# Output bias folded into the output-projection accumulation; residual read straight from the loaded x buffer

A Trainium2 kernel in raw Bass, reviewed for correctness before it was run.

## The reference

~~~python
import numpy as np
import jax
import jax.numpy as jnp
def _softmax(x, axis=-1):
    return jax.nn.softmax(x, axis=axis)
def _gelu(x):
    return jax.nn.gelu(x, approximate=True)
def _silu(x):
    return jax.nn.silu(x)
def _sigmoid(x):
    return jax.nn.sigmoid(x)
def _layernorm(x, axis=-1, eps=1e-05):
    m = jnp.mean(x, axis=axis, keepdims=True)
    v = jnp.var(x, axis=axis, keepdims=True)
    return (x - m) / jnp.sqrt(v + eps)
def _scatter_add(tgt, idx, src, axis=0):
    return tgt.at[idx].add(src)
def _segment_sum(src, seg, n):
    return jax.ops.segment_sum(src, seg, n)
kernel_name = 'mk_adj_resnorm_d1_adj_r2_0924a8'
def setup_inputs(seed: int=0):
    np.random.seed(seed)
    _w = jnp.asarray
    def _rec_inputs():
        import jax
        import jax.numpy as jnp
        _gk = jax.random.key(seed)
        x = 7.22e-05 + 1 * jax.random.normal(jax.random.fold_in(_gk, 1), (64, 128, 512), jnp.float32)
        _w = (1.0 + jnp.arange(128, dtype=jnp.float32)) ** (-0.5)
        _w = _w / _w.mean()
        _pij = jnp.clip(0.125 * _w[:, None] * _w[None, :], 0.0, 1.0)
        _a = jax.random.uniform(jax.random.fold_in(_gk, 2), (64, 128, 128)) < _pij
        _a = jnp.logical_or(_a, jnp.eye(128, dtype=bool))
        adj = _a.astype(jnp.int32)
        return (x, adj)
    x, adj = _rec_inputs()
    def _L0_gnn_setup():
        import jax, jax.numpy as jnp
        import numpy as np
        import math
        D_MODEL = 512
        N_HEADS = 16
        D_HEAD = D_MODEL // N_HEADS
        B, S = (4, 1024)
        key = jax.random.key(seed)
        ks = jax.random.split(key, 10)
        x = jax.random.normal(ks[0], (B, S, D_MODEL), dtype=jnp.float32)
        mask = jax.random.randint(ks[1], (B, S, S), 0, 2, dtype=jnp.int32)
        eye = jnp.eye(S, dtype=jnp.int32)[None]
        mask = jnp.maximum(mask, eye)
        std = 1.0 / math.sqrt(D_MODEL)
        Wq = jax.random.normal(ks[2], (D_MODEL, D_MODEL), dtype=jnp.float32) * std
        Wk = jax.random.normal(ks[3], (D_MODEL, D_MODEL), dtype=jnp.float32) * std
        Wv = jax.random.normal(ks[4], (D_MODEL, D_MODEL), dtype=jnp.float32) * std
        Wo = jax.random.normal(ks[5], (D_MODEL, D_MODEL), dtype=jnp.float32) * std
        bq = jnp.zeros((D_MODEL,), dtype=jnp.float32)
        bk = jnp.zeros((D_MODEL,), dtype=jnp.float32)
        bv = jnp.zeros((D_MODEL,), dtype=jnp.float32)
        bo = jnp.zeros((D_MODEL,), dtype=jnp.float32)
        return {'x': x, 'mask': mask, 'Wq': Wq, 'bq': bq, 'Wk': Wk, 'bk': bk, 'Wv': Wv, 'bv': bv, 'Wo': Wo, 'bo': bo}
    _L0_gnn_all = _L0_gnn_setup()
    _L0_gnn_in = {k: v for k, v in _L0_gnn_all.items() if k in ('Wq', 'bq', 'Wk', 'bk', 'Wv', 'bv', 'Wo', 'bo')}
    del _L0_gnn_all
    return {'x': x, 'adj': adj, 'L0_gnn_Wq': _L0_gnn_in['Wq'], 'L0_gnn_bq': _L0_gnn_in['bq'], 'L0_gnn_Wk': _L0_gnn_in['Wk'], 'L0_gnn_bk': _L0_gnn_in['bk'], 'L0_gnn_Wv': _L0_gnn_in['Wv'], 'L0_gnn_bv': _L0_gnn_in['bv'], 'L0_gnn_Wo': _L0_gnn_in['Wo'], 'L0_gnn_bo': _L0_gnn_in['bo']}
def reference(x, adj, L0_gnn_Wq, L0_gnn_bq, L0_gnn_Wk, L0_gnn_bk, L0_gnn_Wv, L0_gnn_bv, L0_gnn_Wo, L0_gnn_bo):
    import jax
    import jax.numpy as jnp
    def _L0_gnn_ref(x, mask, Wq, bq, Wk, bk, Wv, bv, Wo, bo):
        import jax, jax.numpy as jnp
        import numpy as np
        import math
        D_MODEL = 512
        N_HEADS = 16
        D_HEAD = D_MODEL // N_HEADS
        B, S = (4, 1024)
        b, s, _ = x.shape
        scale = 1.0 / math.sqrt(D_HEAD)
        def heads(t):
            return t.reshape(b, s, N_HEADS, D_HEAD).transpose(0, 2, 1, 3)
        q = heads(x @ Wq + bq)
        k = heads(x @ Wk + bk)
        v = heads(x @ Wv + bv)
        scores = jnp.einsum('bhqd,bhkd->bhqk', q, k) * scale
        scores = jnp.where(mask[:, None] == 0, -jnp.inf, scores)
        attn = jax.nn.softmax(scores, axis=-1)
        out = jnp.einsum('bhqk,bhkd->bhqd', attn, v)
        out = out.transpose(0, 2, 1, 3).reshape(b, s, D_MODEL)
        return out @ Wo + bo
    x = _layernorm(x + _L0_gnn_ref(x, adj, L0_gnn_Wq, L0_gnn_bq, L0_gnn_Wk, L0_gnn_bk, L0_gnn_Wv, L0_gnn_bv, L0_gnn_Wo, L0_gnn_bo), axis=-1)
    return x
_drawn_inputs = setup_inputs
def setup_inputs(seed=0):
    import zlib
    import numpy as np
    out = dict(_drawn_inputs(seed))
    spreads = {'L0_gnn_bq': (0.0, 0.271),
     'L0_gnn_bk': (0.0, 0.8),
     'L0_gnn_bv': (0.0, 0.1),
     'L0_gnn_bo': (0.0, 0.1)}
    factors = {}
    for name, (base, spread) in spreads.items():
        noise = np.random.default_rng([zlib.crc32(name.encode()), seed]).standard_normal(out[name].shape)
        drawn = base * np.exp(spread * noise) if base else spread * noise
        out[name] = jnp.asarray(drawn.astype(out[name].dtype))
    for name, factor in factors.items():
        out[name] = (out[name] * factor).astype(out[name].dtype)
    return out
~~~

## The kernel before

This version passed the check below.

~~~python
import math
from contextlib import ExitStack
import concourse.bass as bass
from concourse import mybir
F32 = mybir.dt.float32
F16 = mybir.dt.float16
I32 = mybir.dt.int32
ALU = mybir.AluOpType
ACT = mybir.ActivationFunctionType
P = 128
HEADS = 16
UP = 16.0
P_UP = 1024.0
MASKED = -1e30
EPS = 1e-5
GB = 2
QUAD = 32
def build_program(nc, x_rows, x_cols, adj, w_dram, b_cols, bo, out):
    B, S, D = out.shape
    DH = D // HEADS
    KC = D // P
    HC = HEADS // KC
    NG = B // GB
    SLOTS = GB * KC
    TOK = GB * S
    HW = HC * S
    V_LO, V_HI, V_ONE = 0, DH, 2 * DH
    VC = 2 * DH + 1
    VS = 2 * DH + 2
    assert S == P and DH == QUAD and KC == 4 and GB == 2 and NG % 2 == 0 and NG >= 6
    EXP_SCALE = 1.0 / (UP * UP * math.sqrt(DH))
    LAST = NG - 1
    Q, K, V, Y = "q", "k", "v", "y"
    TASKS = ((Q, 0), (Q, 1), (K, 0), (K, 1), (Y, 0), (V, 0), (V, 1), (Y, 1))
    RANK = {(Q, 0): 0, (Q, 1): 1, (K, 0): 2, (K, 1): 3, (V, 0): 4, (V, 1): 5}
    N_SPLIT = len(RANK)
    NB = 2
    def unit(g, s):
        return g * SLOTS + s
    def split_no(g, kind, i):
        return g * N_SPLIT + RANK[kind, i]
    def bank_of(kind, i, prologue=False):
        if prologue:
            return RANK[kind, i] % NB
        return TASKS.index((kind, i)) % NB
    def x_half_no(g, h):
        return g * 2 + h
    def batch(g, b):
        return g * GB + b
    def dma_round(g, k):
        return (g // 2 if isinstance(g, int) else k) + 1
    def turn_round(g, s):
        return 2 * g + s // NT + 1
    NT = 4
    def wait(eng, sem, value):
        if not isinstance(value, int) or value > 0:
            eng.wait_ge(sem, value)
    def at_least(g, n):
        return not isinstance(g, int) or g >= n
    def has_next(g):
        return not isinstance(g, int) or g < LAST
    def has_x_next2(g):
        return not isinstance(g, int) or g < LAST - 1
    def back(g, s, lag):
        return (g, s - lag) if s >= lag else (g - 1, s - lag + SLOTS)
    def exists(g):
        return not isinstance(g, int) or g >= 0
    def all_groups(eng, group):
        group(0, 0, 0)
        group(1, 1, 0)
        with eng.Fori(1, NG // 2 - 1) as k:
            group(2 * k, 0, k)
            group(2 * k + 1, 1, k)
        group(NG - 2, 0, NG // 2 - 1)
        group(NG - 1, 1, NG // 2 - 1)
    with ExitStack() as ctx:
        def sb(name, shape, dt):
            return ctx.enter_context(nc.sbuf_tensor(name, shape, dt))
        def ps(name, shape, dt):
            return ctx.enter_context(nc.psum_tensor(name, shape, dt))
        def sem(name):
            return ctx.enter_context(nc.semaphore(name))
        w_land = [sb(f"w_land{i}", [P, KC, D], F32) for i in range(2)]
        w_hi = {n: sb(f"w{n}_hi", [P, KC, D], F16) for n in "qkvo"}
        w_lo = {n: sb(f"w{n}_lo", [P, KC, D], F16) for n in "qkvo"}
        b_raw = sb("b_raw", [P, 3, KC], F32)
        b_qk_up = sb("b_qk_up", [P, 2, KC], F32)
        b_v_wide = sb("b_v_wide", [P, KC, P], F32)
        b_out = sb("b_out", [P, D], F32)
        minus_half = sb("minus_half", [P, 1], F32)
        masked_out = sb("masked_out", [P, 1], F32)
        x_in = [sb(f"x_in{i}", [P, GB, D], F32) for i in range(2)]
        x_res = sb("x_res", [P, 2, GB, D], F32)
        w_raw = {"q": w_land[0], "k": w_land[1], "v": x_res[:].rearrange("p i b d -> p (i b) d"), "o": w_land[0]}
        adj_in = [sb(f"adj_in{i}", [P, GB, S], I32) for i in range(2)]
        mask = [sb(f"mask{i}", [P, GB, S], F32) for i in range(2)]
        xT_raw = sb("xT_raw", [P, KC, TOK], F32)
        xT_hi = [sb(f"xT_hi{i}", [P, KC, TOK], F16) for i in range(2)]
        xT_lo = [sb(f"xT_lo{i}", [P, KC, TOK], F16) for i in range(2)]
        part = {(n, h): [sb(f"{n}T_{h}{i}", [P, KC, TOK], F16) for i in range(2)] for n in "qk" for h in ("hi", "lo")}
        v_parts = [sb(f"v_parts{i}", [P, GB, HEADS, VS], F16) for i in range(2)]
        masked = [sb(f"masked{i}", [P, HC, S], F32) for i in range(2)]
        minus_max = [sb(f"minus_max{i}", [P, HC], F32) for i in range(2)]
        probs = [sb(f"probs{i}", [P, HW], F32) for i in range(2)]
        p_pair = [sb(f"p_pair{i}", [P, 2 * HW], F16) for i in range(2)]
        pT = [sb(f"pT{i}", [P, 2 * HC, S], F16) for i in range(NT)]
        attn_parts = [sb(f"attn_parts{i}", [P, HC, 2 * DH], F32) for i in range(2)]
        inv_sum = [sb(f"inv_sum{i}", [P, HC], F32) for i in range(2)]
        attn = [sb(f"attn{i}", [P, D], F32) for i in range(2)]
        a_pair = [sb(f"a_pair{i}", [P, 2 * D], F16) for i in range(2)]
        aT = [sb(f"aT{i}", [P, 2 * KC, S], F16) for i in range(2)]
        y = [sb(f"y{i}", [P, D], F32) for i in range(2)]
        stats = [sb(f"stats{i}", [P, 6], F32) for i in range(2)]
        moments = [sb(f"moments{i}", [P, 2], F32) for i in range(2)]
        minus_mean = [sb(f"minus_mean{i}", [P, 1], F32) for i in range(2)]
        var_eps = [sb(f"var_eps{i}", [P, 1], F32) for i in range(2)]
        inv_std = [sb(f"inv_std{i}", [P, 1], F32) for i in range(2)]
        score_ps = [ps(f"score_ps{j}", [P, HC, S], F32) for j in range(HC)]
        proj_ps = [ps(f"proj_ps{i}", [P, D], F32) for i in range(NB)]
        av_ps = [ps(f"av_ps{i}", [P, D], F32) for i in range(2)]
        b_out_ps = av_ps[1]
        av_view = [a[:, 0:HC * VS].rearrange("p (h c) -> p h c", h=HC) for a in av_ps]
        xT_loaded = sem("xT_loaded")
        x_loaded = [sem(f"x_loaded{i}") for i in range(2)]
        adj_loaded = [sem(f"adj_loaded{i}") for i in range(2)]
        w_loaded = {n: [sem(f"w{n}_loaded{c}") for c in range(KC if n == "q" else 1)] for n in "qkvo"}
        bias_loaded = sem("bias_loaded")
        bo_loaded = sem("bo_loaded")
        stored = [sem(f"stored{i}") for i in range(2)]
        p_turned = [sem(f"p_turned{i}") for i in range(NT)]
        a_turned = [sem(f"a_turned{i}") for i in range(2)]
        const_made = sem("const_made")
        ones_made = sem("ones_made")
        w_hi_made = sem("w_hi_made")
        w_lo_made = sem("w_lo_made")
        bias_made = sem("bias_made")
        b_out_mm = sem("b_out_mm")
        b_out_made = sem("b_out_made")
        split_mm = sem("split_mm")
        y_mm = sem("y_mm")
        score_done = sem("score_done")
        av_done = sem("av_done")
        x_hi_done = sem("x_hi_done")
        a_hi_done = sem("a_hi_done")
        split_hi = sem("split_hi")
        exp_done = sem("exp_done")
        p_hi_done = sem("p_hi_done")
        x_lo_done = sem("x_lo_done")
        a_lo_done = sem("a_lo_done")
        split_out = sem("split_out")
        mask_made = sem("mask_made")
        max_done = sem("max_done")
        p_lo_done = sem("p_lo_done")
        inv_done = sem("inv_done")
        norm_done = sem("norm_done")
        y_summed = sem("y_summed")
        stats_done = sem("stats_done")
        moments_done = sem("moments_done")
        attn_done = sem("attn_done")
        res_made = sem("res_made")
        ln_small = sem("ln_small")
        ln_done = sem("ln_done")
        vector_goes = sem("vector_goes")
        gpsimd_goes = sem("gpsimd_goes")
        sync_goes = sem("sync_goes")
        def low_part_x(eng, g, h, par):
            eng.wait_ge(x_hi_done, x_half_no(g, h) + 1)
            half = slice(h * KC // 2, (h + 1) * KC // 2)
            eng.tensor_tensor(xT_lo[par][:, half], xT_raw[:, half], xT_hi[par][:, half],
                              ALU.subtract).then_inc(x_lo_done, 1)
        block = ctx.enter_context(nc.Block())
        @block.sync
        def _(sp):
            def load_x(g, par):
                sp.dma_start(x_in[par][:], x_rows[g]).then_inc(x_loaded[par], 16)
            def load_xT(g):
                sp.dma_start(xT_raw[:], x_cols[g]).then_inc(xT_loaded, 16)
            def load_adj(g, par):
                sp.dma_start(adj_in[par][:], adj[g]).then_inc(adj_loaded[par], 16)
            def load_w(n):
                for c, loaded in enumerate(w_loaded[n]):
                    rows = slice(c, c + 1) if len(w_loaded[n]) > 1 else slice(0, KC)
                    sp.dma_start(w_raw[n][:, rows], w_dram["qkvo".index(n), :, rows]).then_inc(loaded, 16)
            def turn_probs(g, s):
                u = unit(g, s)
                sp.wait_ge(p_lo_done, u + 1)
                sp.sem_inc(sync_goes, 1)
                wait(sp, av_done, u - NT + 1)
                sp.sem_inc(sync_goes, 1)
                sp.dma_start_transpose(pT[s % NT][:], p_pair[s % 2][:]).then_inc(p_turned[s % NT], 16)
            def turn_attn(g, b):
                n = batch(g, b)
                sp.wait_ge(a_lo_done, n + 1)
                sp.sem_inc(sync_goes, 1)
                wait(sp, y_mm, n - 1)
                sp.sem_inc(sync_goes, 1)
                sp.dma_start_transpose(aT[b][:], a_pair[b][:]).then_inc(a_turned[b], 16)
            def store(g, b):
                sp.wait_ge(ln_done, batch(g, b) + 1)
                sp.dma_start(out[batch(g, b)], y[b][:]).then_inc(stored[b], 16)
            def group(g, par, k):
                nxt = 1 - par
                for s in range(SLOTS):
                    before, slot = back(g, s, 1)
                    if exists(before):
                        turn_probs(before, slot)
                    if s == 0 and has_next(g):
                        if at_least(g, 1):
                            sp.wait_ge(mask_made, g)
                        load_adj(g + 1, nxt)
                    if s == 0 and has_x_next2(g):
                        sp.wait_ge(x_lo_done, x_half_no(g + 2, 0))
                        load_xT(g + 2)
                    if s == 1 and at_least(g, 1):
                        if has_next(g):
                            sp.wait_ge(res_made, batch(g, 0))
                            load_x(g + 1, nxt)
                    if s == 2 and at_least(g, 1):
                        turn_attn(g - 1, 0)
                    if s == 2 and at_least(g, 2):
                        store(g - 2, 1)
                    if s == 5 and at_least(g, 1):
                        turn_attn(g - 1, 1)
                    if s == 7 and at_least(g, 1):
                        store(g - 1, 0)
            load_xT(0)
            load_w("q")
            sp.dma_start(b_raw[:], b_cols[:]).then_inc(bias_loaded, 16)
            load_w("k")
            load_w("v")
            sp.wait_ge(x_lo_done, 2)
            load_xT(1)
            load_adj(0, 0)
            sp.wait_ge(w_lo_made, KC)
            load_w("o")
            sp.dma_start(b_out[:], bo.partition_broadcast(P)).then_inc(bo_loaded, 16)
            load_x(0, 0)
            load_x(1, 1)
            all_groups(sp, group)
            turn_probs(LAST, SLOTS - 1)
            turn_attn(LAST, 0)
            store(LAST - 1, 1)
            turn_attn(LAST, 1)
            for b in range(GB):
                store(LAST, b)
            for b in range(GB):
                sp.wait_ge(stored[b], 16 * NG)
        @block.gpsimd
        def _(pool):
            def residual(g, b, par, k):
                pool.wait_ge(x_loaded[par], 16 * dma_round(g, k))
                if at_least(g, 2):
                    pool.wait_ge(y_summed, batch(g - 2, b) + 1)
                pool.tensor_tensor(x_res[:, par, b], x_in[par][:, b], b_out[:], ALU.add).then_inc(res_made, 1)
            def attn_sum(g, s):
                b, c = s // KC, s % KC
                pool.wait_ge(norm_done, unit(g, s) + 1)
                if c == 0 and at_least(g, 1):
                    pool.wait_ge(a_lo_done, batch(g - 1, b) + 1)
                pool.tensor_tensor(attn[b][:, c * P:(c + 1) * P].rearrange("p (h d) -> p h d", h=HC),
                                   attn_parts[s % 2][:, :, V_LO:V_LO + DH], attn_parts[s % 2][:, :, V_HI:V_HI + DH],
                                   ALU.add).then_inc(attn_done, 1)
            def normalize(g, b):
                n = batch(g, b)
                pool.wait_ge(moments_done, n + 1)
                pool.sem_inc(gpsimd_goes, 1)
                pool.tensor_scalar(minus_mean[b][:], moments[b][:, 0:1], -1.0, 0.0, ALU.mult,
                                   ALU.add).then_inc(ln_small, 1)
                pool.tensor_scalar(var_eps[b][:], moments[b][:, 1:2], 1.0, EPS, ALU.mult,
                                   ALU.add).then_inc(ln_small, 1)
                pool.wait_ge(ln_small, n * 3 + 2)
                pool.tensor_tensor(inv_std[b][:], var_eps[b][:], minus_half[:], ALU.pow).then_inc(ln_small, 1)
                pool.wait_ge(ln_small, n * 3 + 3)
                pool.sem_inc(gpsimd_goes, 1)
                pool.tensor_scalar(y[b][:], y[b][:], minus_mean[b][:], inv_std[b][:], ALU.add,
                                   ALU.mult).then_inc(ln_done, 1)
            def group(g, par, k):
                for s in range(SLOTS):
                    before, slot = back(g, s, 3)
                    if exists(before):
                        attn_sum(before, slot)
                    if s == 1 and at_least(g, 2):
                        normalize(g - 2, 1)
                    if s == 2:
                        if not at_least(g, 1):
                            pool.wait_ge(b_out_made, 1)
                        residual(g, 0, par, k)
                    if s == 4:
                        residual(g, 1, par, k)
                    if s in (3, 5) and has_x_next2(g):
                        low_part_x(pool, g + 2, (s - 3) // 2, par)
                    if s == 6 and at_least(g, 1):
                        normalize(g - 1, 0)
            pool.memset(minus_half[:], -0.5).then_inc(const_made, 1)
            pool.memset(masked_out[:], MASKED).then_inc(const_made, 1)
            pool.wait_ge(const_made, 2)
            all_groups(pool, group)
            attn_sum(LAST, SLOTS - 3)
            normalize(LAST - 1, 1)
            attn_sum(LAST, SLOTS - 2)
            attn_sum(LAST, SLOTS - 1)
            normalize(LAST, 0)
            normalize(LAST, 1)
        @block.scalar
        def _(act):
            def high_part_x(g, h, par):
                act.wait_ge(xT_loaded, 16 * (g + 1))
                if at_least(g, 2):
                    act.wait_ge(split_mm, split_no(g - 2, V, 1) + 1)
                half = slice(h * KC // 2, (h + 1) * KC // 2)
                act.activation(xT_hi[par][:, half], xT_raw[:, half], ACT.Copy).then_inc(x_hi_done, 1)
            def high_part_attn(g, b):
                n = batch(g, b)
                act.wait_ge(attn_done, unit(g, KC * (b + 1)))
                if at_least(g, 1):
                    act.wait_ge(a_turned[b], 16 * g)
                act.activation(a_pair[b][:, 0:D], attn[b][:], ACT.Copy, scale=UP).then_inc(a_hi_done, 1)
            def high_part_bank(g, kind, i, par, prologue=False):
                act.wait_ge(split_mm, split_no(g, kind, i) + 1)
                src = proj_ps[bank_of(kind, i, prologue)]
                if kind == V:
                    if at_least(g, 2):
                        act.wait_ge(av_done, unit(g - 1, 0))
                    act.activation(v_parts[par][:, i, :, V_HI:V_HI + DH], src[:].rearrange("p (h d) -> p h d", h=HEADS),
                                   ACT.Copy).then_inc(split_hi, 1)
                    return
                if at_least(g, 2):
                    act.wait_ge(score_done, unit(g - 1, 0))
                row = 0 if kind == Q else 1
                for c in range(2):
                    m = 2 * i + c
                    ins = act.activation(part[kind, "hi"][par][:, m, :], src[:, c * TOK:(c + 1) * TOK], ACT.Identity,
                                         bias=b_qk_up[:, row, m:m + 1])
                ins.then_inc(split_hi, 1)
            def exponentials(g, s):
                u = unit(g, s)
                act.wait_ge(max_done, u + 1)
                wait(act, p_lo_done, u - 1)
                for j in range(HC):
                    ins = act.activation(probs[s % 2][:, j * S:(j + 1) * S], masked[s % 2][:, j], ACT.Exp,
                                         bias=minus_max[s % 2][:, j:j + 1], scale=-1.0)
                ins.then_inc(exp_done, 1)
            def high_part_probs(g, s):
                act.wait_ge(exp_done, unit(g, s) + 1)
                before, slot = back(g, s, 2)
                if exists(before):
                    act.wait_ge(p_turned[slot % NT], 16 * turn_round(before, slot))
                act.activation(p_pair[s % 2][:, 0:HW], probs[s % 2][:], ACT.Copy, scale=P_UP).then_inc(p_hi_done, 1)
            def group(g, par, k):
                nxt = 1 - par
                for s in range(SLOTS):
                    if s > 0 and TASKS[s - 1][0] != Y and has_next(g):
                        high_part_bank(g + 1, *TASKS[s - 1], nxt)
                    exponentials(g, s)
                    high_part_probs(g, s)
                    if s == 3 and at_least(g, 1):
                        high_part_attn(g - 1, 1)
                    if s in (2, 4) and has_x_next2(g):
                        high_part_x(g + 2, (s - 2) // 2, par)
                    if s == 7:
                        high_part_attn(g, 0)
            for h in range(2):
                high_part_x(0, h, 0)
            act.wait_ge(ones_made, 2)
            for n in "qkvo":
                for c in range(KC):
                    if c < len(w_loaded[n]):
                        act.wait_ge(w_loaded[n][c], 16)
                    act.activation(w_hi[n][:, c], w_raw[n][:, c], ACT.Copy, scale=UP).then_inc(w_hi_made, 1)
                if n == "k":
                    act.wait_ge(bias_made, 1)
                    high_part_bank(0, Q, 0, 0, True)
                    high_part_bank(0, Q, 1, 0, True)
                if n == "v":
                    high_part_bank(0, K, 0, 0, True)
                    high_part_bank(0, K, 1, 0, True)
                    for h in range(2):
                        high_part_x(1, h, 1)
                    high_part_bank(0, V, 0, 0, True)
                    high_part_bank(0, V, 1, 0, True)
            all_groups(act, group)
            high_part_attn(LAST, 1)
        @block.vector
        def _(dve):
            def low_part_attn(g, b):
                dve.wait_ge(a_hi_done, batch(g, b) + 1)
                dve.scalar_tensor_tensor(out=a_pair[b][:, D:2 * D], in0=attn[b][:], scalar=UP, in1=a_pair[b][:, 0:D],
                                         op0=ALU.mult, op1=ALU.subtract).then_inc(a_lo_done, 1)
            def low_part_bank(g, kind, i, par, prologue=False):
                dve.wait_ge(split_hi, split_no(g, kind, i) + 1)
                src = proj_ps[bank_of(kind, i, prologue)]
                if kind == V:
                    dve.tensor_tensor(v_parts[par][:, i, :, V_LO:V_LO + DH],
                                      src[:].rearrange("p (h d) -> p h d", h=HEADS),
                                      v_parts[par][:, i, :, V_HI:V_HI + DH], ALU.subtract).then_inc(split_out, 1)
                    return
                row = 0 if kind == Q else 1
                for c in range(2):
                    m = 2 * i + c
                    ins = dve.scalar_tensor_tensor(out=part[kind, "lo"][par][:, m, :], in0=src[:, c * TOK:(c + 1) * TOK],
                                                   scalar=b_qk_up[:, row, m:m + 1], in1=part[kind, "hi"][par][:, m, :],
                                                   op0=ALU.add, op1=ALU.subtract)
                ins.then_inc(split_out, 1)
            def low_part_probs(g, s):
                dve.wait_ge(p_hi_done, unit(g, s) + 1)
                dve.scalar_tensor_tensor(out=p_pair[s % 2][:, HW:2 * HW], in0=probs[s % 2][:], scalar=P_UP,
                                         in1=p_pair[s % 2][:, 0:HW], op0=ALU.mult,
                                         op1=ALU.subtract).then_inc(p_lo_done, 1)
            def masked_max(g, s, par):
                u = unit(g, s)
                dve.wait_ge(score_done, u + 1)
                wait(dve, exp_done, u - 1)
                if s == 0:
                    dve.wait_ge(mask_made, g + 1)
                dve.sem_inc(vector_goes, 1)
                for j in range(HC):
                    ins = dve.tensor_tensor_reduce(masked[s % 2][:, j], score_ps[j][:, s % HC], mask[par][:, s // KC],
                                                   -EXP_SCALE, 3.0e38, ALU.add, ALU.min,
                                                   minus_max[s % 2][:, j:j + 1])
                ins.then_inc(max_done, 1)
            def head_norm(g, s):
                u = unit(g, s)
                dve.wait_ge(av_done, u + 1)
                dve.reciprocal(inv_sum[s % 2][:], av_view[s % 2][:, :, V_ONE]).then_inc(inv_done, 1)
                dve.wait_ge(inv_done, u + 1)
                wait(dve, attn_done, u - 1)
                dve.tensor_tensor(attn_parts[s % 2][:], av_view[s % 2][:, :, 0:2 * DH],
                                  inv_sum[s % 2][:].unsqueeze(2).to_broadcast([P, HC, 2 * DH]),
                                  ALU.mult).then_inc(norm_done, 1)
            def y_and_moments(g, b, par):
                n = batch(g, b)
                dve.wait_ge(y_mm, n + 1)
                dve.wait_ge(res_made, n + 1)
                if at_least(g, 1):
                    dve.wait_ge(stored[b], 16 * g)
                dve.scalar_tensor_tensor(out=y[b][:], in0=proj_ps[bank_of(Y, b)][:], scalar=1.0 / (UP * UP),
                                         in1=x_res[:, par, b], op0=ALU.mult, op1=ALU.add).then_inc(y_summed, 1)
                dve.wait_ge(y_summed, n + 1)
                dve.bn_stats(stats[b][:], y[b][:]).then_inc(stats_done, 1)
                dve.wait_ge(stats_done, n + 1)
                if at_least(g, 1):
                    dve.wait_ge(ln_done, batch(g - 1, b) + 1)
                dve.sem_inc(vector_goes, 1)
                dve.bn_aggr(moments[b][:], stats[b][:]).then_inc(moments_done, 1)
            def make_mask(g, par, k):
                dve.wait_ge(adj_loaded[par], 16 * dma_round(g, k))
                if at_least(g, 2):
                    dve.wait_ge(max_done, unit(g - 1, 0))
                dve.scalar_tensor_tensor(out=mask[par][:].rearrange("p b t -> p (b t)"),
                                         in0=adj_in[par][:].rearrange("p b t -> p (b t)"), scalar=0.0,
                                         in1=masked_out[:].to_broadcast([P, TOK]), op0=ALU.is_equal,
                                         op1=ALU.mult).then_inc(mask_made, 1)
            def group(g, par, k):
                nxt = 1 - par
                for s in range(SLOTS):
                    masked_max(g, s, par)
                    before, slot = back(g, s, 1)
                    if exists(before):
                        low_part_probs(before, slot)
                    if s > 0 and TASKS[s - 1][0] != Y and has_next(g):
                        low_part_bank(g + 1, *TASKS[s - 1], nxt)
                    before, slot = back(g, s, 3)
                    if exists(before):
                        head_norm(before, slot)
                    if s == 0 and at_least(g, 2):
                        y_and_moments(g - 2, 1, par)
                    if s == 1 and at_least(g, 1):
                        low_part_attn(g - 1, 0)
                    if s == 4 and at_least(g, 1):
                        low_part_attn(g - 1, 1)
                    if s == 5 and at_least(g, 1):
                        y_and_moments(g - 1, 0, nxt)
                    if s == 1 and not at_least(g, 1):
                        dve.wait_ge(b_out_mm, 1)
                        dve.wait_ge(bo_loaded, 16)
                        dve.tensor_tensor(b_out[:], b_out_ps[:], b_out[:], ALU.add).then_inc(b_out_made, 1)
                    if s == 7 and has_next(g):
                        make_mask(g + 1, nxt, k + par)
            for i in range(2):
                dve.memset(v_parts[i][:, :, :, V_ONE:VC], UP).then_inc(ones_made, 1)
            for h in range(2):
                low_part_x(dve, 0, h, 0)
            for i, n in enumerate("qkvo"):
                if n == "o":
                    dve.wait_ge(const_made, 2)
                    make_mask(0, 0, 0)
                for c in range(KC):
                    dve.wait_ge(w_hi_made, i * KC + c + 1)
                    dve.scalar_tensor_tensor(out=w_lo[n][:, c], in0=w_raw[n][:, c], scalar=UP, in1=w_hi[n][:, c],
                                             op0=ALU.mult, op1=ALU.subtract).then_inc(w_lo_made, 1)
                if n == "q":
                    dve.wait_ge(bias_loaded, 16)
                    dve.tensor_scalar(b_qk_up[:], b_raw[:, 0:2], UP, None, ALU.mult).then_inc(bias_made, 1)
                    dve.tensor_copy(b_v_wide[:], b_raw[:, 2].unsqueeze(2).to_broadcast([P, KC, P])).then_inc(bias_made, 1)
                if n == "k":
                    dve.wait_ge(bias_made, 1)
                    low_part_bank(0, Q, 0, 0, True)
                    low_part_bank(0, Q, 1, 0, True)
                if n == "v":
                    low_part_bank(0, K, 0, 0, True)
                    low_part_bank(0, K, 1, 0, True)
                    for h in range(2):
                        low_part_x(dve, 1, h, 1)
                    low_part_bank(0, V, 0, 0, True)
                    low_part_bank(0, V, 1, 0, True)
            all_groups(dve, group)
            low_part_probs(LAST, SLOTS - 1)
            head_norm(LAST, SLOTS - 3)
            y_and_moments(LAST - 1, 1, 1 - LAST % 2)
            low_part_attn(LAST, 0)
            head_norm(LAST, SLOTS - 2)
            head_norm(LAST, SLOTS - 1)
            low_part_attn(LAST, 1)
            y_and_moments(LAST, 0, LAST % 2)
            y_and_moments(LAST, 1, LAST % 2)
        @block.tensor
        def _(pe):
            def mm(dst, lhsT, rhs, first, last):
                return pe.matmul(dst, lhsT, rhs, start=first, stop=last)
            def weight_made(kind, ki):
                pe.wait_ge(w_lo_made, "qkvo".index(kind) * KC + ki + 1)
            def qk_bank(kind, half, dst, par, fresh):
                for c in range(2):
                    cols = slice((2 * half + c) * P, (2 * half + c + 1) * P)
                    o = dst[:, c * TOK:(c + 1) * TOK]
                    for ki in range(KC):
                        if fresh and c == 0:
                            weight_made(kind, ki)
                        hi, lo = w_hi[kind][:, ki, cols], w_lo[kind][:, ki, cols]
                        mm(o, hi, xT_hi[par][:, ki], ki == 0, False)
                        mm(o, hi, xT_lo[par][:, ki], False, False)
                        ins = mm(o, lo, xT_hi[par][:, ki], False, ki == KC - 1)
                return ins
            def v_bank(b, dst, par, fresh):
                toks = slice(b * S, (b + 1) * S)
                for ki in range(KC):
                    if fresh:
                        weight_made(V, ki)
                    mm(dst[:], xT_hi[par][:, ki, toks], w_hi[V][:, ki], ki == 0, False)
                    mm(dst[:], xT_hi[par][:, ki, toks], w_lo[V][:, ki], False, False)
                    ins = mm(dst[:], xT_lo[par][:, ki, toks], w_hi[V][:, ki], False, ki == KC - 1)
                return ins
            def split_bank(g, kind, i, par, fresh=False, prologue=False):
                dst = proj_ps[bank_of(kind, i, prologue)]
                if kind == V:
                    ins = v_bank(i, dst, par, fresh)
                else:
                    ins = qk_bank(kind, i, dst, par, fresh)
                ins.then_inc(split_mm, 1)
            def y_bank(g, b):
                pe.wait_ge(a_turned[b], 16 * (g + 1))
                dst = proj_ps[bank_of(Y, b)]
                for ki in range(KC):
                    if not at_least(g, 1):
                        weight_made("o", ki)
                    mm(dst[:], aT[b][:, ki], w_hi["o"][:, ki], ki == 0, False)
                    mm(dst[:], aT[b][:, ki], w_lo["o"][:, ki], False, False)
                    ins = mm(dst[:], aT[b][:, KC + ki], w_hi["o"][:, ki], False, ki == KC - 1)
                ins.then_inc(y_mm, 1)
            def step_bank(g, s, par):
                kind, i = TASKS[s]
                nxt = 1 - par
                if kind == Y:
                    if not at_least(g, 1):
                        return
                    if has_next(g):
                        pe.wait_ge(split_out, split_no(g + 1, *TASKS[s - 2]) + 1)
                    elif i == 0:
                        pe.wait_ge(split_out, split_no(g, V, 1) + 1)
                    else:
                        pe.wait_ge(y_summed, batch(g - 2, 1) + 1)
                    y_bank(g - 1, i)
                    return
                if not has_next(g):
                    return
                if s == 0:
                    pe.wait_ge(x_lo_done, x_half_no(g + 2, 0))
                if s == 0 or s == 1 and not at_least(g, 2):
                    pe.wait_ge(split_out, split_no(g, V, s if not at_least(g, 1) else 1 - s) + 1)
                elif s == 1:
                    pe.wait_ge(y_summed, batch(g - 2, 1) + 1)
                elif s == 6 and at_least(g, 1):
                    pe.wait_ge(y_summed, batch(g - 1, 0) + 1)
                else:
                    pe.wait_ge(split_out, split_no(g + 1, *TASKS[s - 2 if s < 6 else 2]) + 1)
                split_bank(g + 1, kind, i, nxt)
            def scores(g, s, par):
                u = unit(g, s)
                b, c = s // KC, s % KC
                if s == 0:
                    pe.wait_ge(split_out, split_no(g, K, 1) + 1)
                wait(pe, max_done, u)
                toks = slice(b * S, (b + 1) * S)
                for n, (qh, kh) in enumerate((("hi", "hi"), ("hi", "lo"), ("lo", "hi"), ("lo", "lo"))):
                    for j in range(HC):
                        rows = slice(QUAD * j, QUAD * (j + 1))
                        ins = mm(score_ps[j][:, s % HC], part[Q, qh][par][rows, c, toks], part[K, kh][par][rows, c, toks],
                                 n == 0, n == 3)
                ins.then_inc(score_done, 1)
            def attend(g, s, par):
                u = unit(g, s)
                b, c = s // KC, s % KC
                pe.wait_ge(p_turned[s % NT], 16 * turn_round(g, s))
                wait(pe, norm_done, u - 1)
                if c == 0:
                    pe.wait_ge(split_out, split_no(g, V, b) + 1)
                if isinstance(g, int) and u == 1:
                    pe.wait_ge(b_out_made, 1)
                for j in range(HC):
                    h = HC * c + j
                    mm(av_view[s % 2][:, j, 0:VC], pT[s % NT][:, j], v_parts[par][:, b, h, 0:VC], True, False)
                    ins = mm(av_view[s % 2][:, j, V_HI:VC], pT[s % NT][:, HC + j], v_parts[par][:, b, h, V_HI:VC],
                             False, True)
                ins.then_inc(av_done, 1)
            def group(g, par, k):
                nxt = 1 - par
                for s in range(SLOTS):
                    step_bank(g, s, par)
                    before, slot = back(g, s, 2)
                    if exists(before):
                        attend(before, slot, par if s >= 2 else nxt)
                    if s < SLOTS - 1:
                        scores(g, s + 1, par)
                    elif has_next(g):
                        scores(g + 1, 0, nxt)
            pe.wait_ge(x_lo_done, 2)
            for kind, i in RANK:
                if kind != Q:
                    pe.wait_ge(split_out, split_no(0, kind, i) - 1)
                split_bank(0, kind, i, 0, fresh=i == 0, prologue=True)
            pe.wait_ge(w_loaded["o"][0], 16)
            pe.wait_ge(bias_made, 2)
            for ki in range(KC):
                ins = mm(b_out_ps[:], b_v_wide[:, ki], w_raw["o"][:, ki], ki == 0, ki == KC - 1)
            ins.then_inc(b_out_mm, 1)
            scores(0, 0, 0)
            all_groups(pe, group)
            attend(LAST, SLOTS - 2, LAST % 2)
            pe.wait_ge(y_summed, batch(LAST - 1, 0) + 1)
            y_bank(LAST, 0)
            attend(LAST, SLOTS - 1, LAST % 2)
            pe.wait_ge(y_summed, batch(LAST - 1, 1) + 1)
            y_bank(LAST, 1)
def layouts(x, adj, weights, biases, bo):
    import numpy as np
    B, S, D = x.shape
    KC = D // P
    return {
        "x_rows": x.reshape(B // GB, GB, S, D).transpose(0, 2, 1, 3),
        "x_cols": x.reshape(B // GB, GB * S, KC, P).transpose(0, 3, 2, 1),
        "adj": adj.reshape(B // GB, GB, S, S).transpose(0, 2, 1, 3),
        "weights": np.stack([w.reshape(KC, P, D).transpose(1, 0, 2) for w in weights]),
        "biases": np.stack([b.reshape(KC, P).T for b in biases], axis=1),
        "bo": bo,
    }
def kernel(x, adj, L0_gnn_Wq, L0_gnn_bq, L0_gnn_Wk, L0_gnn_bk, L0_gnn_Wv, L0_gnn_bv, L0_gnn_Wo, L0_gnn_bo):
    import numpy as np
    import concourse.bacc as bacc
    from concourse.bass_utils import run_bass_kernel_spmd
    nc = bacc.Bacc("TRN2", target_bir_lowering=False, num_devices=1)
    x, adj, bo = np.asarray(x), np.asarray(adj), np.asarray(L0_gnn_bo)
    weights = [np.asarray(w) for w in (L0_gnn_Wq, L0_gnn_Wk, L0_gnn_Wv, L0_gnn_Wo)]
    biases = [np.asarray(b) for b in (L0_gnn_bq, L0_gnn_bk, L0_gnn_bv)]
    arrays = {n: np.ascontiguousarray(a) for n, a in layouts(x, adj, weights, biases, bo).items()}
    args = [nc.dram_tensor(n, a.shape, mybir.dt.from_np(a.dtype), kind="ExternalInput").ap()
            for n, a in arrays.items()]
    out = nc.dram_tensor("out", x.shape, F32, kind="ExternalOutput").ap()
    build_program(nc, *args, out)
    return run_bass_kernel_spmd(nc, [arrays], core_ids=[0]).results[0]["out"]
~~~

## The change

The GpSimd pass that built x + bias into a separate residual buffer is removed. The folded bias (bv@Wo + bo) is split once into fp16 high and low rows, and one extra matmul against a row-selecting matrix opens each output-projection accumulation with it. VectorE then adds x directly from `x_in`, which also takes over as the landing area for the V weights. This saves 8 KiB per partition before the small new tensors, and a per-batch GpSimd instruction.

~~~diff
--- before.py
+++ after.py
@@ -86,13 +86,15 @@
         b_raw = sb("b_raw", [P, 3, KC], F32)
         b_qk_up = sb("b_qk_up", [P, 2, KC], F32)
         b_v_wide = sb("b_v_wide", [P, KC, P], F32)
         b_out = sb("b_out", [P, D], F32)
+        b_out_rows = sb("b_out_rows", [P, D], F16)
+        b_out_hi = sb("b_out_hi", [P, D], F16)
+        row_pick = sb("row_pick", [P, P], F16)
         minus_half = sb("minus_half", [P, 1], F32)
         masked_out = sb("masked_out", [P, 1], F32)
-        x_in = [sb(f"x_in{i}", [P, GB, D], F32) for i in range(2)]
-        x_res = sb("x_res", [P, 2, GB, D], F32)
-        w_raw = {"q": w_land[0], "k": w_land[1], "v": x_res[:].rearrange("p i b d -> p (i b) d"), "o": w_land[0]}
+        x_in = sb("x_in", [P, 2, GB, D], F32)
+        w_raw = {"q": w_land[0], "k": w_land[1], "v": x_in[:].rearrange("p i b d -> p (i b) d"), "o": w_land[0]}
         adj_in = [sb(f"adj_in{i}", [P, GB, S], I32) for i in range(2)]
         mask = [sb(f"mask{i}", [P, GB, S], F32) for i in range(2)]
         xT_raw = sb("xT_raw", [P, KC, TOK], F32)
         xT_hi = [sb(f"xT_hi{i}", [P, KC, TOK], F16) for i in range(2)]
@@ -156,9 +158,8 @@
         y_summed = sem("y_summed")
         stats_done = sem("stats_done")
         moments_done = sem("moments_done")
         attn_done = sem("attn_done")
-        res_made = sem("res_made")
         ln_small = sem("ln_small")
         ln_done = sem("ln_done")
         vector_goes = sem("vector_goes")
         gpsimd_goes = sem("gpsimd_goes")
@@ -171,9 +172,9 @@
         block = ctx.enter_context(nc.Block())
         @block.sync
         def _(sp):
             def load_x(g, par):
-                sp.dma_start(x_in[par][:], x_rows[g]).then_inc(x_loaded[par], 16)
+                sp.dma_start(x_in[:, par], x_rows[g]).then_inc(x_loaded[par], 16)
             def load_xT(g):
                 sp.dma_start(xT_raw[:], x_cols[g]).then_inc(xT_loaded, 16)
             def load_adj(g, par):
                 sp.dma_start(adj_in[par][:], adj[g]).then_inc(adj_loaded[par], 16)
@@ -210,12 +211,14 @@
                         load_adj(g + 1, nxt)
                     if s == 0 and has_x_next2(g):
                         sp.wait_ge(x_lo_done, x_half_no(g + 2, 0))
                         load_xT(g + 2)
-                    if s == 1 and at_least(g, 1):
-                        if has_next(g):
-                            sp.wait_ge(res_made, batch(g, 0))
-                            load_x(g + 1, nxt)
+                    if s == 1:
+                        if at_least(g, 2):
+                            sp.wait_ge(y_summed, batch(g - 2, 1) + 1)
+                        elif g == 0:
+                            sp.wait_ge(w_lo_made, 3 * KC)
+                        load_x(g, par)
                     if s == 2 and at_least(g, 1):
                         turn_attn(g - 1, 0)
                     if s == 2 and at_least(g, 2):
                         store(g - 2, 1)
@@ -233,10 +236,8 @@
             load_adj(0, 0)
             sp.wait_ge(w_lo_made, KC)
             load_w("o")
             sp.dma_start(b_out[:], bo.partition_broadcast(P)).then_inc(bo_loaded, 16)
-            load_x(0, 0)
-            load_x(1, 1)
             all_groups(sp, group)
             turn_probs(LAST, SLOTS - 1)
             turn_attn(LAST, 0)
             store(LAST - 1, 1)
@@ -246,13 +247,8 @@
             for b in range(GB):
                 sp.wait_ge(stored[b], 16 * NG)
         @block.gpsimd
         def _(pool):
-            def residual(g, b, par, k):
-                pool.wait_ge(x_loaded[par], 16 * dma_round(g, k))
-                if at_least(g, 2):
-                    pool.wait_ge(y_summed, batch(g - 2, b) + 1)
-                pool.tensor_tensor(x_res[:, par, b], x_in[par][:, b], b_out[:], ALU.add).then_inc(res_made, 1)
             def attn_sum(g, s):
                 b, c = s // KC, s % KC
                 pool.wait_ge(norm_done, unit(g, s) + 1)
                 if c == 0 and at_least(g, 1):
@@ -280,21 +276,20 @@
                     if exists(before):
                         attn_sum(before, slot)
                     if s == 1 and at_least(g, 2):
                         normalize(g - 2, 1)
-                    if s == 2:
-                        if not at_least(g, 1):
-                            pool.wait_ge(b_out_made, 1)
-                        residual(g, 0, par, k)
-                    if s == 4:
-                        residual(g, 1, par, k)
                     if s in (3, 5) and has_x_next2(g):
                         low_part_x(pool, g + 2, (s - 3) // 2, par)
                     if s == 6 and at_least(g, 1):
                         normalize(g - 1, 0)
             pool.memset(minus_half[:], -0.5).then_inc(const_made, 1)
             pool.memset(masked_out[:], MASKED).then_inc(const_made, 1)
-            pool.wait_ge(const_made, 2)
+            pool.memset(b_out_rows[:], 0.0).then_inc(const_made, 1)
+            pool.memset(row_pick[:], 0.0).then_inc(const_made, 1)
+            pool.wait_ge(const_made, 4)
+            for r in range(2):
+                pool.memset(row_pick[QUAD * r:QUAD * r + 1], UP).then_inc(const_made, 1)
+            pool.wait_ge(const_made, 6)
             all_groups(pool, group)
             attn_sum(LAST, SLOTS - 3)
             normalize(LAST - 1, 1)
             attn_sum(LAST, SLOTS - 2)
@@ -426,16 +421,16 @@
                 wait(dve, attn_done, u - 1)
                 dve.tensor_tensor(attn_parts[s % 2][:], av_view[s % 2][:, :, 0:2 * DH],
                                   inv_sum[s % 2][:].unsqueeze(2).to_broadcast([P, HC, 2 * DH]),
                                   ALU.mult).then_inc(norm_done, 1)
-            def y_and_moments(g, b, par):
+            def y_and_moments(g, b, par, k):
                 n = batch(g, b)
                 dve.wait_ge(y_mm, n + 1)
-                dve.wait_ge(res_made, n + 1)
+                dve.wait_ge(x_loaded[par], 16 * dma_round(g, k))
                 if at_least(g, 1):
                     dve.wait_ge(stored[b], 16 * g)
                 dve.scalar_tensor_tensor(out=y[b][:], in0=proj_ps[bank_of(Y, b)][:], scalar=1.0 / (UP * UP),
-                                         in1=x_res[:, par, b], op0=ALU.mult, op1=ALU.add).then_inc(y_summed, 1)
+                                         in1=x_in[:, par, b], op0=ALU.mult, op1=ALU.add).then_inc(y_summed, 1)
                 dve.wait_ge(y_summed, n + 1)
                 dve.bn_stats(stats[b][:], y[b][:]).then_inc(stats_done, 1)
                 dve.wait_ge(stats_done, n + 1)
                 if at_least(g, 1):
@@ -462,19 +457,27 @@
                     before, slot = back(g, s, 3)
                     if exists(before):
                         head_norm(before, slot)
                     if s == 0 and at_least(g, 2):
-                        y_and_moments(g - 2, 1, par)
+                        y_and_moments(g - 2, 1, par, k - 1)
                     if s == 1 and at_least(g, 1):
                         low_part_attn(g - 1, 0)
                     if s == 4 and at_least(g, 1):
                         low_part_attn(g - 1, 1)
                     if s == 5 and at_least(g, 1):
-                        y_and_moments(g - 1, 0, nxt)
+                        y_and_moments(g - 1, 0, nxt, k + par - 1)
                     if s == 1 and not at_least(g, 1):
                         dve.wait_ge(b_out_mm, 1)
                         dve.wait_ge(bo_loaded, 16)
                         dve.tensor_tensor(b_out[:], b_out_ps[:], b_out[:], ALU.add).then_inc(b_out_made, 1)
+                        dve.wait_ge(b_out_made, 1)
+                        dve.tensor_scalar(b_out_hi[:], b_out[:], UP, None, ALU.mult).then_inc(b_out_made, 1)
+                        dve.wait_ge(b_out_made, 2)
+                        dve.wait_ge(const_made, 4)
+                        dve.tensor_copy(b_out_rows[0:QUAD], b_out_hi[0:QUAD]).then_inc(b_out_made, 1)
+                        lows = slice(QUAD, 2 * QUAD)
+                        dve.scalar_tensor_tensor(out=b_out_rows[lows], in0=b_out[lows], scalar=UP, in1=b_out_hi[lows],
+                                                 op0=ALU.mult, op1=ALU.subtract).then_inc(b_out_made, 1)
                     if s == 7 and has_next(g):
                         make_mask(g + 1, nxt, k + par)
             for i in range(2):
                 dve.memset(v_parts[i][:, :, :, V_ONE:VC], UP).then_inc(ones_made, 1)
@@ -505,15 +508,15 @@
                     low_part_bank(0, V, 1, 0, True)
             all_groups(dve, group)
             low_part_probs(LAST, SLOTS - 1)
             head_norm(LAST, SLOTS - 3)
-            y_and_moments(LAST - 1, 1, 1 - LAST % 2)
+            y_and_moments(LAST - 1, 1, 1 - LAST % 2, (LAST - 1) // 2)
             low_part_attn(LAST, 0)
             head_norm(LAST, SLOTS - 2)
             head_norm(LAST, SLOTS - 1)
             low_part_attn(LAST, 1)
-            y_and_moments(LAST, 0, LAST % 2)
-            y_and_moments(LAST, 1, LAST % 2)
+            y_and_moments(LAST, 0, LAST % 2, LAST // 2)
+            y_and_moments(LAST, 1, LAST % 2, LAST // 2)
         @block.tensor
         def _(pe):
             def mm(dst, lhsT, rhs, first, last):
                 return pe.matmul(dst, lhsT, rhs, start=first, stop=last)
@@ -549,12 +552,16 @@
                 ins.then_inc(split_mm, 1)
             def y_bank(g, b):
                 pe.wait_ge(a_turned[b], 16 * (g + 1))
                 dst = proj_ps[bank_of(Y, b)]
+                if not at_least(g, 1):
+                    pe.wait_ge(b_out_made, 4)
+                    pe.wait_ge(const_made, 6)
+                mm(dst[:], row_pick[:], b_out_rows[:], True, False)
                 for ki in range(KC):
                     if not at_least(g, 1):
                         weight_made("o", ki)
-                    mm(dst[:], aT[b][:, ki], w_hi["o"][:, ki], ki == 0, False)
+                    mm(dst[:], aT[b][:, ki], w_hi["o"][:, ki], False, False)
                     mm(dst[:], aT[b][:, ki], w_lo["o"][:, ki], False, False)
                     ins = mm(dst[:], aT[b][:, KC + ki], w_hi["o"][:, ki], False, ki == KC - 1)
                 ins.then_inc(y_mm, 1)
             def step_bank(g, s, par):
~~~

## The check

The check is the build for the chip, then a run in the instruction-level simulator with its race detector on. The run must end, and the outputs must be finite and agree with the reference within bounds. The ways it can end:

A. it passes
B. a data race: two accesses to the same memory (SBUF, PSUM or DRAM) that nothing orders, a PSUM bank conflict among them
C. a semaphore race: a wait that different increments can meet, or an increment or clear that is not ordered with a wait and can change what the wait sees
D. deadlock or hang: instructions wait on each other for ever, whether the build finds the cycle, the simulator stops, or the run times out
E. NaN or inf turns up in an output or on the way
F. wrong values: finite, but they differ from the reference by more than the check allows
G. a read of memory that was never written or still holds another tile's data, or an access out of bounds
H. the build refuses the kernel: no space, an operand or instruction that the hardware rules do not allow, or a check of the builder such as low-precision accumulation
I. the chip stops the program with an error

## The review, before the run

**x_in, now shared with the V weights.** `load_w("v")` fills all of `x_in` in the prologue. ScalarE reads it after `w_loaded`, and VectorE reads it after `w_hi_made`. The first `load_x(0, 0)` sits behind `sp.wait_ge(w_lo_made, 3 * KC)`. That is 12, reached only after the last V low part, which itself waited for the V high part. `load_x(1, 1)` has no wait of its own, but follows on the same queue after that one. PE never reads `w_raw["v"]`. Safe.

**x_in reuse across groups.** Group g's load waits `y_summed >= batch(g - 2, 1) + 1`, which is 2g-2. That covers both reads of the same half by group g-2, since `y_summed` rises once per batch in VectorE order. For g=2 it waits for 2, batches 0 and 1. In the loop `at_least` is true for a runtime g, so the `elif g == 0` branch is never taken there.

**x_loaded counts.** There is one load per group and parity, so group g is load number g//2+1 on its semaphore.
- `y_and_moments(g - 2, 1, par, k - 1)` gives 16·k. For g=2k or 2k+1 that is the right round.
- `y_and_moments(g - 1, 0, nxt, k + par - 1)` gives 16·k for g=2k (group 2k-1) and 16·(k+1) for g=2k+1 (group 2k). Both are right.
- The tail passes integers and uses g//2.

A later load on the same semaphore is issued only after VectorE has waited for the earlier one, so two loads never mix.

**Deadlock.** SP's new wait at s=1 follows `turn_probs(g, 0)`, which needs `low_part_probs(g, 0)`. VectorE runs that at s=1, after `y_and_moments(g - 2, 1)` at s=0. The new wait is therefore already met when reached. VectorE's `x_loaded` wait for group g-1 concerns a load issued one SP group earlier. Closed.

**const_made.** GpSimd alone increments it: four memsets, a wait for 4, then two row memsets up to 6. VectorE's old wait for 2 still means `minus_half` and `masked_out`, because increments come in engine order. `attn_done` already relies on that order from GpSimd. Overwriting rows 0 and 32 of `row_pick` follows the wait for 4, as the eight cores require. VectorE waits for 4 before overwriting `b_out_rows`; PE waits for 6.

**b_out_made.** VectorE alone increments it: sum, high part, high copy, low part. It waits for 1 and then 2 before reading its own results. PE's `attend` at u==1 still waits for 1, which frees `av_ps[1]`. `y_bank(0, b)` waits for 4, and later groups are covered by PE order because neither operand is written again.

**PSUM.** `mm(dst[:], row_pick[:], b_out_rows[:], True, False)` opens the group, the old `ki == 0` start is now False, and the final stop is unchanged. The waits that protect `proj_ps` are in `step_bank` or the tail, before `y_bank`, so the earlier first write is still behind them. Output is 512 fp32, one bank.

**Numerics.** `row_pick` holds 16 in rows 0 and 32 only. `b_out_rows` holds hi(16b) in partitions 0–31 and the remainder in 32–63, with zeros elsewhere. The product is 16·(hi+lo) = 256·b, and `y_and_moments` scales by 1/256. All partitions of `b_out` are equal, because `b_v_wide` repeats its column and `bo` is broadcast, so rows 0 and 32 agree. 16·b is of order a few, well inside fp16. All 128 partitions of both operands are initialised, so no NaN can enter through the zero rows.

**Legality and space.** Partition starts are 0 and 32. The low-part instruction's inputs and output all start at 32. Matmul operands are both fp16. Space: `x_res` frees 8 KiB per partition and 2.25 KiB is added.

**Lost transitive ordering.** Removing `res_made` could have dropped an order that something else used. `y` is guarded by `stored`, `moments` by `ln_done`, `attn` by `a_lo_done`, `xT_raw` and `xT_lo` by their own semaphores, and `adj_in` by `mask_made`. None relied on the residual.

The place that deserves the least trust is `x_in`, with its double role and recomputed rounds; the numbers above close it.

A 0.91, B 0.03, C 0.01, D 0.015, E 0.005, F 0.015, G 0.005, H 0.01, I 0.00

Forecast: A

## The result

The version passed the check. It also gave the right result on a Trainium2 chip.

## An earlier try

An earlier version of this change failed with a data race:

~~~text
RaceCondition: Serialization hazard (Pool instruction with Q7 core 0 writing SBUF partitions 32-47 then Pool instruction with Q7 core 2 writing SBUF partitions 32-47): the earlier instruction is Pool instruction #10 and engine Pool is only synchronized with Pool instructions through #8 when the current instruction issues; two Q7 cores both reading, or both writing, the same 16 SBUF partitions at the same time can corrupt data and hang the Pool engine (seen on trn2 hardware). Make the Pool engine wait for the earlier instruction's completion before it issues the current one.
Earlier instruction:
I-559 :  PL Memset out=[dt.float16@row_pick_set+4096:[[128, 1], [1, 128]]] mode=Const constant=19456  update:S[const_made]++1
Current instruction:
I-561 :  PL TensorTensor wait:S[norm_done]>=1 out=[dt.float32@attn0_set:[[512, 128], [1, 128]]] in=[dt.float32@attn_parts0_set:[[256, 128], [64, 4], [1, 32]], dt.float32@attn_parts0_set+32:[[256, 128], [64, 4], [1, 32]]] op=AluOpType.add  update:S[attn_done]++1
~~~

From that version to this one:

~~~diff
--- before.py
+++ after.py
@@ -288,6 +288,7 @@
             pool.wait_ge(const_made, 4)
             for r in range(2):
                 pool.memset(row_pick[QUAD * r:QUAD * r + 1], UP).then_inc(const_made, 1)
+            pool.wait_ge(const_made, 6)
             all_groups(pool, group)
             attn_sum(LAST, SLOTS - 3)
             normalize(LAST - 1, 1)
~~~

## Why

**Pool's own wait for 6.** This is the one place where the evidence decides directly. The two row memsets, `pool.memset(row_pick[QUAD * r:QUAD * r + 1], UP)`, write one partition each. In the earlier try nothing made Pool wait for them before the first `attn_sum`. The detector paired the one at `row_pick_set+4096` (row 32, so r = 1) with the first `attn_sum`, a 128-partition instruction writing `attn0`.

The bytes belong to different tensors. The conflict is that Q7 core 0 and Q7 core 2 both write SBUF partitions 32-47. The one-row instruction at partition 32 is run by core 0, while the full instruction gives those partitions to core 2.

The later instruction did wait, on `norm_done`, but by the message Pool was then synchronized only through Pool instruction #8. Up to that point VectorE had waited for `const_made` 2 and 4, never 6, and PE's wait for 6 comes only later, in `y_bank(0, 0)`. The only change to the passing version is `pool.wait_ge(const_made, 6)` before `all_groups(pool, group)`. The wait for 4 does the same job ahead of the row memsets; dropping it was not run.

**x_in as V landing and x buffer.** ScalarE and VectorE read the V weights from `x_in` in the prologue. `load_x(0, 0)` now comes at s = 1 of group 0, after `turn_probs(0, 0)` and `sp.wait_ge(w_lo_made, 3 * KC)`. Left in SP's prologue, where only `w_lo_made` 4 had been waited for, it could have overwritten weights still being split (not run).

Group 1's load has no wait of its own and follows on the same queue. From group 2 on `sp.wait_ge(y_summed, batch(g - 2, 1) + 1)` stands before the load. Both VectorE reads of that half by group g-2 lie behind that count.

**Round numbers.** Group g needs 16·(g//2 + 1) on its parity's semaphore.
- With g = 2k + par, `y_and_moments(g - 2, 1, par, k - 1)` gives 16·k.
- `y_and_moments(g - 1, 0, nxt, k + par - 1)` gives 16·k or 16·(k + 1).

Passing `k` in the first call would make VectorE wait at s = 0 for group g's load. SP issues that load at s = 1, behind `turn_probs(g, 0)`, which needs `p_lo_done` from VectorE's s = 1. That would be a cycle (not run). Leaving `par` out of the second call would let the previous load satisfy the wait (not run).

**Accumulation.** `mm(dst[:], row_pick[:], b_out_rows[:], True, False)` starts the group, and the former `ki == 0` is now `False`. Had that stayed, the second start would have cleared the written-bits of the bank. By the rule in the Trainium skill's page on PSUM, the bias would then be overwritten on the chip without an error (not run). The waits guarding `proj_ps` stand before `y_bank`, so the added matmul is also behind them.

**Bias operands.** `b_out_made` runs sum, high part, row copy, low part. VectorE waits for 1 and 2 before reading its own results, and PE waits for 4. `b_out_rows` and `row_pick` are zeroed over all 128 partitions, so the unused contraction rows contribute 0 rather than NaN. The value is 16·(hi + lo) of 16·b, which is 256·b up to the fp16 rounding of the low part, and it is scaled by 1/256.

**Not settled.** The numerical margin, any gain in speed and the effect of each other wait are not shown. Only Pool's wait for 6 has a run without it.

## On a chip

This version also gave the right result on a Trainium2 chip, so the pass is confirmed for that run. For the earlier try, the tool message says such overlapping Q7 accesses can corrupt data and hang the Pool engine, as seen on trn2 hardware. No chip run of that try is shown, so whether it would have gone wrong there is open.

## The review in hindsight

The forecast was right. The rounds of `x_loaded`, the moved load and the start flag were each worked out and closed.

There is one real gap, on the line that separated failure from success. The review says "GpSimd alone increments it: four memsets, a wait for 4, then two row memsets up to 6" and assigns the 6 only to PE. It never mentions `pool.wait_ge(const_made, 6)`, nor asks what orders the row memsets against the next Pool instruction. Its remark "as the eight cores require" covers only the overwrite of the same tensor.

With that wait gone, the review as argued would still have forecast a pass, and the earlier try shows a data race there. The statement that `x_in` deserves the least trust also pointed away from this place. The Trainium skill's GPSIMD Engine Reference warns that consecutive Pool instructions are no barrier between cores. The core that serves a one-row instruction at partition 32 is shown by the tool message, not by that page.

## What to carry to other kernels

When a change adds a Pool instruction that covers only some partitions, such as a one-row memset, check which Pool instructions come before and after it and whether Pool waits for the earlier one of each pair to complete. Different tensors do not make the pair safe: in the earlier try the conflict was two Q7 cores writing the same 16 SBUF partitions. A wait on another engine's semaphore helps only if the increment it waits for is itself ordered after the completion of the Pool instruction in question. When a matmul over the same output is put in front of an accumulation group, move the start flag to it and clear the old one.
